# A change to a kernel

A Trainium2 kernel in Tile for eight cores. Each change is traced through the code before it is run; then its result is given, and at the end why.

## The inputs

From the reference program:

~~~python
kernel_name = 'mk_seq_postln_d1_jaxref_r8_5776bb'
~~~

The reference program's inputs, by name, type and shape, before any split over the cores:

~~~text
L0_attn_x: bfloat16 [8, 1024, 128]
L0_attn_wq: bfloat16 [128, 128]
L0_attn_wk: bfloat16 [128, 128]
L0_attn_wv: bfloat16 [128, 256]
L0_attn_wg: bfloat16 [128, 256]
L0_attn_wo: bfloat16 [256, 128]
L0_ffn_router_weight: bfloat16 [8, 128]
L0_ffn_gate_up_proj: bfloat16 [8, 256, 128]
L0_ffn_down_proj: bfloat16 [8, 128, 128]
~~~

## The kernel

This version passes the check below.

~~~python
from collections import defaultdict
import ml_dtypes
import numpy as np
from concourse import bass, mybir
A = mybir.AluOpType
F = mybir.ActivationFunctionType
AX = mybir.AxisListType
bf = mybir.dt.bfloat16
f32 = mybir.dt.float32
i32 = mybir.dt.int32
u32 = mybir.dt.uint32
S, D, NH, KD, HD = 1024, 128, 8, 16, 32
NC_, G, GT = 8, 4, 256
EPS = 1e-5
def input_shard_spec():
    return {"L0_attn_x": (("core_a", "core_b", "hbm"), None, None)}
def _tables():
    lin = np.linspace(0.0, 1.0, KD // 2, dtype=np.float32)
    ang = np.repeat((1.0 / np.float32(10000.0) ** lin).astype(np.float32), 2).astype(np.float64)
    pos = np.arange(S, dtype=np.float64)
    ld = np.log1p(-(2.0 ** (-5.0 - np.arange(NH, dtype=np.float64))))
    cos, sin = np.cos(pos[:, None] * ang), np.sin(pos[:, None] * ang)
    sgn = np.where(np.arange(KD) % 2 == 0, -1.0, 1.0)
    norm = np.cumsum(np.exp(pos[:, None] * ld[None, :]), axis=0)
    qs = np.exp((pos[:, None] - S / 2) * ld) / np.sqrt(norm)
    ks = np.exp(-(pos[:, None] - S / 2) * ld) * KD**-0.5
    q = np.stack([cos[:, None, :] * qs[:, :, None], (sin * sgn)[:, None, :] * qs[:, :, None]], axis=2)
    q = q.reshape(S, 2, 128).transpose(2, 1, 0)
    k = np.stack([cos[:, None, :] * ks[:, :, None], (sin * sgn)[:, None, :] * ks[:, :, None]], axis=1)
    k = k.reshape(NC_, 128, 256).transpose(1, 0, 2)
    b = ml_dtypes.bfloat16
    return np.ascontiguousarray(q).astype(b), np.ascontiguousarray(k).astype(b)
def _consts():
    b = ml_dtypes.bfloat16
    eye = np.eye(128)
    tri = (np.arange(128)[:, None] <= np.arange(128)[None, :]).astype(np.float64)
    cen = eye - 1.0 / 128
    blk = (np.arange(128)[:, None] // 32 == np.arange(4)[None, :]).astype(np.float64)
    ones = np.ones((128, 1))
    return np.concatenate([eye, tri, cen, blk, blk / 32, ones], axis=1).astype(b)
def _sel():
    s = np.zeros((8, 2, 128))
    for h in range(8):
        s[h, h // 4, (h % 4) * 32 : (h % 4) * 32 + 32] = 1
    return s.astype(ml_dtypes.bfloat16)
BA = [[24000.0, 18000.0, 12000.0, 6000.0] for _ in range(3)]
BM = [24000.0, 18000.0, 12000.0, 6000.0]
WINDOW = 60.0
PREP, PREP2, PREP3 = 24000.0, 18000.0, 12000.0
ENG = {}
TICK, COLS, PHASE = 3413.0, 3060, 1813.0
DVE_MASK = [(0, 1), (0, 1), (0,), (0,)]
POOL_W = [(0,), (0,), (0,), ()]
class Plan:
    CROSS = {"PE": 197, "V": 160, "A": 185, "P": 260, "D": 0}
    def __init__(self, banks):
        self.ops, self.banks = [], banks
    def op(self, eng, dur, reads, writes, fn, prio=0.0, cold=1.9, share=1.0):
        self.ops.append(dict(i=len(self.ops), e=eng, d=dur, r=list(reads), w=list(writes), fn=fn, p=prio, c=cold, s=share, deps=set(), succ=set()))
    def solve(self):
        window = WINDOW
        ops = self.ops
        writers, readers = defaultdict(list), defaultdict(list)
        users = defaultdict(set)
        for o in ops:
            for b in o["r"]:
                o["deps"].update(writers[b])
                readers[b].append(o["i"])
            for b in o["w"]:
                o["deps"].update(readers[b])
                o["deps"].update(writers[b])
                if readers[b]:
                    writers[b], readers[b] = [], []
                writers[b].append(o["i"])
            for b in o["r"] + o["w"]:
                if b[0] == "#":
                    users[b].add(o["i"])
            o["deps"].discard(o["i"])
        for o in ops:
            for j in o["deps"]:
                ops[j]["succ"].add(o["i"])
        rank = [0.0] * len(ops)
        for o in reversed(ops):
            t = 0.0
            for j in o["succ"]:
                t = max(t, rank[j] + self.lat(o, ops[j]))
            rank[o["i"]] = t + o["d"]
        fin, free = {}, defaultdict(float)
        left = {b: set(u) for b, u in users.items()}
        held, slots = {}, [0.0] * self.banks
        ndeps = [len(o["deps"]) for o in ops]
        ready = {o["i"]: 0.0 for o in ops if not o["deps"]}
        order, ticks = [], defaultdict(float)
        while ready:
            best = {}
            for i, t in ready.items():
                o = ops[i]
                need = [b for b in o["w"] if b[0] == "#" and b not in held]
                if need:
                    if len(slots) < len(need):
                        continue
                    t = max(t, sorted(slots)[len(need) - 1])
                t = max(t, free[o["e"]])
                best.setdefault(o["e"], []).append((t, i))
            assert best, "no bank free"
            pick = None
            for e, c in best.items():
                t0 = min(c)[0]
                t, i = min(((t, i) for t, i in c if t <= t0 + window), key=lambda a: (-(rank[a[1]] + ops[a[1]]["p"]), a[1]))
                if pick is None or t < pick[0]:
                    pick = (t, i)
            t, i = pick
            o = ops[i]
            del ready[i]
            for b in o["w"]:
                if b[0] == "#" and b not in held:
                    held[b] = True
                    slots.remove(min(slots))
            d = o["d"]
            o["fill"] = 0
            if o["e"] == "PE":
                gap = t - free["PE"] - 60
                while free["PE"] > 0 and gap > 0:
                    tick = int((t - gap + PHASE) // TICK)
                    n = 107 if ticks[tick - 1] >= COLS else 214
                    if gap < n:
                        break
                    ticks[tick] += 256
                    gap -= n
                    o["fill"] += 1
                tick = int((t + PHASE) // TICK)
                if ticks[tick - 1] < COLS:
                    d *= o["c"]
                ticks[tick] += o["s"] * o["d"] / 0.44
            f = t + d
            fin[i] = f
            o["f"] = d
            free[o["e"]] = f
            order.append((t, i))
            for b in set(o["r"] + o["w"]):
                if b in left:
                    left[b].discard(i)
                    if not left[b]:
                        slots.append(max(fin[u] + self.CROSS.get(ops[u]["e"], 0) for u in users[b]))
            for j in o["succ"]:
                ndeps[j] -= 1
                if ndeps[j] == 0:
                    ready[j] = max(fin[k] + self.lat(ops[k], ops[j]) for k in ops[j]["deps"])
        assert len(order) == len(ops)
        self.end = max(fin.values())
        self.busy = {e: sum(o["d"] for o in ops if o["e"] == e) for e in free}
        order.sort(key=lambda a: a[0])
        self.trace = [(t, ops[i]) for t, i in order]
        return [ops[i] for _, i in order]
    def lat(self, a, b):
        if a["e"] == b["e"]:
            return {"PE": 0.0, "V": 127.0, "A": 130.0, "P": 60.0}.get(a["e"], 0.0)
        return self.CROSS.get(a["e"], 0)
def ps(n):
    return 1.042 * n + 68
def fast(n):
    return 0.52 * n + 68
def act(n):
    return 0.833 * n + 52
def pool(n):
    return 2.02 * n + 106
def mm(*n):
    return sum(max(0.44 * k, 28.0) for k in n)
def kernel(tc, ins, outs):
    nc = tc.nc
    V, SC, P, T = nc.vector, nc.scalar, nc.gpsimd, nc.tensor
    x, out = ins["L0_attn_x"], outs[0]
    qnp, knp = _tables()
    qtab_d = nc.inline_tensor(qnp, name="qtab_c")
    ktab_d = nc.inline_tensor(knp, name="ktab_c")
    const_d = nc.inline_tensor(_consts(), name="misc_c")
    sel_d = nc.inline_tensor(_sel(), name="sel_c")
    iota_d = nc.inline_tensor(np.tile(np.arange(8, dtype=np.float32), (128, 1)), name="iota_c")
    with (
        tc.sbuf_pool(name="one", bufs=1) as one,
        tc.tile_pool(name="dr", bufs=1, space=bass.MemoryType.DRAM) as dr,
        tc.psum_pool(name="pst", bufs=1) as pst,
        tc.psum_pool(name="ps", bufs=6) as ps_pool,
    ):
        xs = one.tile([128, NC_, 128], bf, name="xs")
        cst = one.tile([128, 393], bf, name="cst")
        sel = one.tile([8, 2, 128], bf, name="sel")
        W = one.tile([128, 512], bf, name="W")
        wg = one.tile([128, 2, 128], bf, name="wg")
        wq = one.tile([128, 128], bf, name="wq")
        qtab = one.tile([128, 2, S], bf, name="qtab")
        ktab = one.tile([128, NC_, 256], bf, name="ktab")
        gu = one.tile([128, 16, 128], bf, name="gu")
        dn = one.tile([128, 8, 128], bf, name="dn")
        wo = one.tile([128, 2, 128], bf, name="wo")
        rw = one.tile([8, 128], bf, name="rw")
        iota = one.tile([128, 8], f32, name="iota")
        xv = x[0].rearrange("(c p) d -> p c d", p=128)
        nc.sync.dma_start(out=xs[:, 0:4], in_=xv[:, 0:4])
        nc.scalar.dma_start(out=cst[:], in_=const_d[:])
        nc.scalar.dma_start(out=W[:, 0:128], in_=ins["L0_attn_wk"][:])
        nc.sync.dma_start(out=W[:, 256:512], in_=ins["L0_attn_wv"][:])
        nc.scalar.dma_start(out=wq[:], in_=ins["L0_attn_wq"][:])
        nc.sync.dma_start(out=ktab[:, 0:4], in_=ktab_d[:, 0:4])
        nc.sync.dma_start(out=qtab[:, :, 0:512], in_=qtab_d[:, :, 0:512])
        nc.sync.dma_start(out=wg[:].rearrange("p k d -> p (k d)"), in_=ins["L0_attn_wg"][:])
        nc.sync.dma_start(out=xs[:, 4:8], in_=xv[:, 4:8])
        nc.sync.dma_start(out=ktab[:, 4:8], in_=ktab_d[:, 4:8])
        nc.sync.dma_start(out=qtab[:, :, 512:1024], in_=qtab_d[:, :, 512:1024])
        nc.sync.dma_start(out=wo[:], in_=ins["L0_attn_wo"].rearrange("(k p) d -> p k d", p=128))
        nc.sync.dma_start(out=rw[:], in_=ins["L0_ffn_router_weight"][:])
        nc.sync.dma_start(out=sel[:], in_=sel_d[:])
        nc.sync.dma_start(out=iota[:], in_=iota_d[:])
        nc.sync.dma_start(out=gu[:], in_=ins["L0_ffn_gate_up_proj"].rearrange("e (u f) h -> f (e u) h", u=2))
        nc.sync.dma_start(out=dn[:], in_=ins["L0_ffn_down_proj"].rearrange("e h f -> h e f"))
        ident, tri, cen = cst[:, 0:128], cst[:, 128:256], cst[:, 256:384]
        blk4, blkm, ones = cst[:, 384:388], cst[:, 388:392], cst[:, 392:393]
        zero = one.tile([128, 512], bf, name="zero")
        V.memset(zero[:], 0.0)
        v = one.tile([128, NC_, NH, 33], bf, name="v")
        V.memset(v[:, :, :, 32:33], 1.0)
        mhalf = one.tile([128, 2], f32, name="mhalf")
        V.memset(mhalf[:], -0.5)
        warm = one.tile([128, 1], f32, name="warm")
        SC.activation(warm[:], zero[:, 0:1], F.Silu)
        def sb(shape, dt, name):
            return one.tile(shape, dt, name=name)
        Wq2 = sb([128, 2, 4, 2, KD], bf, "Wq2")
        xT = sb([128, S], bf, "xT")
        wo_c = sb([128, 2, 136], bf, "wo_c")
        wr_lo = sb([128, 2, 8], bf, "wr_lo")
        cx = sb([128, 136], bf, "cx")
        rw_lo = sb([128, 8], bf, "rw_lo")
        rwT = sb([128, 8], bf, "rwT")
        woT = sb([128, 2, 128], bf, "woT")
        guT = sb([128, 16, 128], bf, "guT")
        dnTc = sb([128, 8, 128], bf, "dnTc")
        Q2 = sb([128, 2, S], bf, "Q2")
        K2 = sb([128, 2, S], bf, "K2")
        kr = sb([128, NC_, NH, 2, KD], bf, "kr")
        kprod = sb([128, NC_, 2, 128], bf, "kprod")
        sgT = sb([128, 2, S], bf, "sgT")
        sm = [[sb([128, 2, 2, 128], bf, f"sm{g}_{r}") for r in range(4)] for g in range(G)]
        stb = [sb([128, 2, 33], bf, f"stb{i}") for i in range(NC_)]
        kb = [sb([128, 2, 4], bf, f"kb{i}") for i in range(NC_)]
        hT = sb([128, S], bf, "hT")
        wdr = [dr.tile([8, GT], bf, name=f"wdr{g}") for g in range(G)]
        wbc = [sb([128, 8, GT], bf, f"wbc{g}") for g in range(G)]
        mine = [sb([128, 2, 128], bf, f"mine{g}") for g in range(G)]
        recv = [sb([128, 8, 256], bf, f"recv{g}") for g in range(G)]
        st = pst.tile([128, 2, 33], f32, name="st")
        plan = Plan(6)
        tiles = {}
        def bank(name, shape, dt):
            if name not in tiles:
                tiles[name] = ps_pool.tile(shape, dt, name="p_" + name[1:], tag="b")
            return tiles[name]
        def move(eng, n, dst, src):
            return (fast(n), lambda: V.tensor_copy(dst(), src())) if eng == "V" else (act(n), lambda: SC.copy(dst(), src()))
        def mop(key, n, reads, writes, dst, src, pr):
            eng = ENG.get(key, "V")
            d, fn = move(eng, n, dst, src)
            plan.op(eng, d, reads, writes, fn, pr)
        for name, t in (
            ("xs0", 2800), ("cst", 3080), ("wk", 3270), ("wv", 3470), ("ktab0", 4300), ("wq", 4450), ("qtab0", 5250), ("wg", 5400),
            ("xs1", 6150), ("ktab1", 6900), ("qtab1", 7700), ("wo", 8100), ("rw", 8100), ("sel", 8100), ("iota", 8200),
            ("gu", 11200), ("dn", 12600),
        ):
            plan.op("L" + name, t, [], [name], None, 0)
        op = plan.op
        wp = pst.tile([128, 256], f32, name="wp")
        def fill(n):
            for _ in range(n):
                T.matmul(wp[:], lhsT=zero[:, 0:128], rhs=zero[:, 0:256], start=True, stop=True)
        def warmup():
            fill(14)
        op("PE", 1400, [], ["warm"], warmup, 1e6)
        wk2 = W[:, 0:256].rearrange("p (s m two) -> p s m two", s=2, two=2)
        wqv = wq[:].rearrange("p (t h d) -> p t h d", t=2, h=4)
        wqs = wq[:].rearrange("p (t h m two) -> p t h m two", t=2, h=4, two=2)
        for i in range(2):
            op("P", 176, ["wk"], ["wk2"], lambda i=i: P.tensor_copy(wk2[:, 1, :, i], wk2[:, 0, :, 1 - i]), PREP)
        for t in range(2):
            w2v = Wq2[:, t, :, 1].rearrange("p h (m two) -> p h m two", two=2)
            op("P", 160, ["wq"], ["Wq2"], lambda t=t: P.tensor_copy(Wq2[:, t, :, 0], wqv[:, t]), PREP)
            for i in range(2):
                op("P", 160, ["wq"], ["Wq2"], lambda t=t, i=i, w2v=w2v: P.tensor_copy(w2v[:, :, :, i], wqs[:, t, :, :, 1 - i]), PREP)
        def make_xT(hf):
            def tr():
                p_ = bank(f"#xT{hf}", [128, 512], bf)
                for c in range(4):
                    T.transpose(p_[:, c * 128 : c * 128 + 128], xs[:, hf * 4 + c], ident)
            op("PE", mm(128, 128, 128, 128), [f"xs{hf}", "cst"], [f"#xT{hf}"], tr, (PREP, PREP2)[hf])
            op(
                "V", fast(512), [f"#xT{hf}"], [f"xT{hf}"],
                lambda: V.tensor_copy(xT[:, hf * 512 : hf * 512 + 512], bank(f"#xT{hf}", None, None)[:]), (PREP, PREP2)[hf])
        def prep_router():
            def a1():
                T.transpose(bank("#rw", [128, 8], bf)[:], rw[:], ident[0:8, 0:8])
            op("V", 105, ["cst"], ["cx0"], lambda: V.tensor_copy(cx[:, 0:128], cen), PREP2)
            op("PE", 28, ["rw", "cst"], ["#rw"], a1, PREP2)
            op("V", 75, ["#rw"], ["rwT"], lambda: V.tensor_copy(rwT[:], tiles["#rw"][:]), PREP2)
            op("PE", 28, ["rwT", "cst"], ["#rwc"], lambda: T.matmul(bank("#rwc", [128, 8], f32)[:], lhsT=cen, rhs=rwT[:], start=True, stop=True), PREP2)
            op("V", 77, ["#rwc"], ["cx1"], lambda: V.tensor_copy(cx[:, 128:136], tiles["#rwc"][:]), PREP2)
            op("V", 77, ["#rwc", "cx1"], ["rw_lo"], lambda: V.tensor_tensor(rw_lo[:], tiles["#rwc"][:], cx[:, 128:136], A.subtract), PREP2)
            def a2():
                for k in range(2):
                    T.transpose(bank("#woT", [128, 2, 128], bf)[:, k], wo[:, k], ident)
            op("PE", mm(128, 128), ["wo", "cst"], ["#woT"], a2, PREP2)
            op("V", fast(256), ["#woT"], ["woT"], lambda: V.tensor_copy(woT[:], tiles["#woT"][:]), PREP2)
            def a3():
                pr = bank("#wr", [128, 2, 136], f32)
                for k in range(2):
                    T.matmul(pr[:, k], lhsT=woT[:, k], rhs=cx[:], start=True, stop=False)
                    T.matmul(pr[:, k, 128:136], lhsT=woT[:, k], rhs=rw_lo[:], start=False, stop=True)
            op("PE", mm(136, 136, 8, 8), ["woT", "cx0", "cx1", "rw_lo"], ["#wr"], a3, PREP2)
            op("V", ps(272), ["#wr"], ["wo_c"], lambda: V.tensor_copy(wo_c[:], tiles["#wr"][:]), PREP2)
            op(
                "V", 85, ["#wr", "wo_c"], ["wr_lo"],
                lambda: V.tensor_tensor(wr_lo[:], tiles["#wr"][:, :, 128:136], wo_c[:, :, 128:136], A.subtract), PREP2)
        def prep_experts():
            for b in range(4):
                def tr(b=b):
                    p_ = bank(f"#ew{b}", [128, 4, 128], bf)
                    for i in range(4):
                        T.transpose(p_[:, i], gu[:, b * 4 + i], ident)
                op("PE", mm(128, 128, 128, 128), ["gu", "cst"], [f"#ew{b}"], tr, PREP3)
                mop(
                    f"guT{b}", 512, [f"#ew{b}"], [f"guT{b}"],
                    lambda b=b: guT[:, b * 4 : b * 4 + 4], lambda b=b: tiles[f"#ew{b}"][:], PREP3,
                )
            for b in range(2):
                def tr(b=b):
                    p_ = bank(f"#ed{b}", [128, 4, 128], f32)
                    for i in range(4):
                        T.matmul(p_[:, i], lhsT=dn[:, b * 4 + i], rhs=cen, start=True, stop=True)
                op("PE", mm(128, 128, 128, 128), ["dn", "cst"], [f"#ed{b}"], tr, PREP3)
                op("A", act(512), [f"#ed{b}"], [f"dnT{b}"], lambda b=b: SC.copy(dnTc[:, b * 4 : b * 4 + 4], tiles[f"#ed{b}"][:]), PREP3)
        def project(g, pr):
            gs = slice(g * GT, g * GT + GT)
            xt, half = f"xT{g // 2}", g // 2
            for cc in range(2):
                c = 2 * g + cc
                def kv(c=c):
                    p1 = bank(f"#kv{c}", [128, 512], f32)
                    T.matmul(p1[:], lhsT=xT[:, c * 128 : c * 128 + 128], rhs=W[:], start=True, stop=True)
                op("PE", mm(512), [xt, "wk", "wk2", "wv"], [f"#kv{c}"], kv, pr)
                op(
                    "V", ps(256), [f"#kv{c}", f"ktab{half}"], [f"kprod{c}"],
                    lambda c=c: V.tensor_tensor(
                        kprod[:, c].rearrange("p s d -> p (s d)"), tiles[f"#kv{c}"][:, 0:256], ktab[:, c], A.mult
                    ), pr,
                )
                op(
                    "A", act(256), [f"#kv{c}"], [f"v{c}"],
                    lambda c=c: SC.copy(v[:, c, :, 0:32], tiles[f"#kv{c}"][:, 256:512].rearrange("p (h d) -> p h d", h=NH)), pr,
                )
                def dup(c=c):
                    a0, a1 = (
                        kprod[:, c, s].rearrange("p (h d) -> p h d", h=NH).unsqueeze(2).to_broadcast([128, NH, 2, KD]) for s in range(2)
                    )
                    (V if ENG.get(f"kr{c}") == "V" else P).tensor_tensor(kr[:, c], a0, a1, A.add)
                eng = ENG.get(f"kr{c}", "P")
                op(eng, pool(256) if eng == "P" else fast(256), [f"kprod{c}"], [f"kr{c}"], dup, pr)
            def qm():
                p_ = bank(f"#q{g}", [128, 2, GT], f32)
                for t in range(2):
                    T.matmul(p_[:, t], lhsT=Wq2[:, t].rearrange("p h s d -> p (h s d)"), rhs=xT[:, gs], start=True, stop=True)
            op("PE", mm(512), [xt, "Wq2"], [f"#q{g}"], qm, pr)
            op(
                "V", ps(512), [f"#q{g}", f"qtab{half}"], [f"Q2_{g}"],
                lambda: V.tensor_tensor(Q2[:, :, gs], tiles[f"#q{g}"][:], qtab[:, :, gs], A.mult), pr,
            )
            def gm():
                p_ = bank(f"#g{g}", [128, 2, GT], f32)
                for t in range(2):
                    T.matmul(p_[:, t], lhsT=wg[:, t], rhs=xT[:, gs], start=True, stop=True)
            op("PE", mm(512), [xt, "wg"], [f"#g{g}"], gm, pr)
            op("A", act(512), [f"#g{g}"], [f"sgT{g}"], lambda: SC.activation(sgT[:, :, gs], tiles[f"#g{g}"][:], F.Silu), pr)
            def kt():
                pk = bank(f"#kT{g}", [128, 2, 2, 128], bf)
                for cc in range(2):
                    for t in range(2):
                        T.transpose(pk[:, t, cc], kr[:, 2 * g + cc, 4 * t : 4 * t + 4].rearrange("p h s d -> p (h s d)"), ident)
            op("PE", mm(128, 128, 128, 128), [f"kr{2 * g}", f"kr{2 * g + 1}", "cst"], [f"#kT{g}"], kt, pr)
            mop(
                f"K2_{g}", 512, [f"#kT{g}"], [f"K2_{g}"],
                lambda: K2[:, :, gs].rearrange("p t (c j) -> p t c j", c=2), lambda: tiles[f"#kT{g}"][:], pr,
            )
        def scores(g, pr):
            for r in range(4):
                def sc(r=r):
                    rows = slice(32 * r, 32 * r + 32)
                    s_ = bank(f"#s{g}{r}", [128, 2, 2, 128], f32)
                    for cc in range(2):
                        sl = slice((2 * g + cc) * 128, (2 * g + cc) * 128 + 128)
                        for t in range(2):
                            T.matmul(
                                s_[:, cc, t], lhsT=K2[rows, t, sl], rhs=Q2[rows, t, sl], start=True, stop=True, tile_position=(32 * r, 0)
                            )
                op("PE", mm(128, 128, 128, 128), [f"K2_{g}", f"Q2_{g}"], [f"#s{g}{r}"], sc, pr, 1.9, 0.25)
                def views(r=r):
                    return (a[:].rearrange("p c t i -> p (c t) i") for a in (sm[g][r], tiles[f"#s{g}{r}"]))
                if r in DVE_MASK[g]:
                    def mask(views=views):
                        mv, sv = views()
                        V.tensor_tensor(mv, sv, tri.unsqueeze(1).to_broadcast([128, 4, 128]), A.mult)
                    op("V", ps(512), [f"#s{g}{r}", "cst"], [f"sm{g}{r}"], mask, pr)
                else:
                    def evac(views=views):
                        mv, sv = views()
                        SC.copy(mv, sv)
                    def tria(views=views):
                        mv, _ = views()
                        P.affine_select(
                            mv, mv, pattern=[[0, 4], [1, 128]], compare_op=A.is_ge, fill=0.0, base=0, channel_multiplier=-1
                        )
                    op("A", act(512), [f"#s{g}{r}"], [f"su{g}{r}"], evac, pr)
                    op("P", 579, [f"su{g}{r}"], [f"sm{g}{r}"], tria, pr)
            cs = [(cc, 2 * g + cc, slice((2 * g + cc) * 128, (2 * g + cc) * 128 + 128), slice(cc * 128, cc * 128 + 128)) for cc in range(2)]
            for cc, c, sl, ol in cs:
                if c == NC_ - 1:
                    continue
                def stm(c=c):
                    if c == 0:
                        T.matmul(st[:].rearrange("p t d -> p (t d)"), lhsT=ident, rhs=zero[:, 0:66], start=True, stop=True)
                    for t in range(2):
                        for r in range(4):
                            T.matmul(
                                st[32 * r : 32 * r + 32, t],
                                lhsT=kr[:, c, 4 * t + r].rearrange("p s d -> p (s d)"),
                                rhs=v[:, c, 4 * t + r],
                                start=False,
                                stop=True,
                                skip_group_check=True,
                                tile_position=(0, 32 * r),
                            )
                op("PE", 170, [f"kr{c}", f"v{c}", "cst"], ["st"], stm, pr, 1.0, 0.3)
                op("V", 133, ["st"], [f"stb{c + 1}"], lambda c=c: V.tensor_copy(stb[c + 1][:], st[:]), pr)
                op(
                    "V", 77, ["st", "cst"], [f"kb{c + 1}"],
                    lambda c=c: V.tensor_tensor(
                        kb[c + 1][:],
                        st[:, :, 32:33].to_broadcast([128, 2, 4]),
                        blk4.unsqueeze(1).to_broadcast([128, 2, 4]),
                        A.mult,
                    ), pr,
                )
            sms = [f"sm{g}{r}" for r in range(4)]
            vs = [f"v{2 * g}", f"v{2 * g + 1}"]
            stbs = [f"stb{c}" for c in (2 * g, 2 * g + 1) if c]
            kbs = [f"kb{c}" for c in (2 * g, 2 * g + 1) if c]
            def avm():
                av = bank(f"#av{g}", [128, 2, GT], f32)
                T.matmul(av[:].rearrange("p t i -> p (t i)"), lhsT=ident, rhs=zero[:], start=True, stop=True)
                for cc, c, sl, ol in cs:
                    if c > 0:
                        for t in range(2):
                            for r in range(4):
                                rows = slice(32 * r, 32 * r + 32)
                                T.matmul(
                                    av[rows, t, ol],
                                    lhsT=stb[c][rows, t, 0:32],
                                    rhs=Q2[rows, t, sl],
                                    start=False,
                                    stop=False,
                                    tile_position=(32 * r, 32 * r),
                                    skip_group_check=True,
                                )
                for cc, c, sl, ol in cs:
                    for t in range(2):
                        for r in range(4):
                            T.matmul(
                                av[32 * r : 32 * r + 32, t, ol],
                                lhsT=v[:, c, 4 * t + r, 0:32],
                                rhs=sm[g][r][:, cc, t],
                                start=False,
                                stop=True,
                                tile_position=(0, 32 * r),
                                skip_group_check=True,
                            )
            op("PE", 850, sms + vs + stbs + [f"Q2_{g}", "cst"], [f"#av{g}"], avm, pr, 1.9, 0.6)
            def rsm():
                stat = bank(f"#stat{g}", [128, 2, 2, NH], f32)
                T.matmul(stat[:].rearrange("p c k h -> p (c k h)"), lhsT=ident, rhs=zero[:, 0:32], start=True, stop=False)
                for cc, c, sl, ol in cs:
                    for t in range(2):
                        if c > 0:
                            T.matmul(stat[:, cc, 0, 4 * t : 4 * t + 4], lhsT=Q2[:, t, sl], rhs=kb[c][:, t], start=False, stop=False)
                        for r in range(4):
                            h = 4 * t + r
                            T.matmul(stat[:, cc, 0, h : h + 1], lhsT=sm[g][r][:, cc, t], rhs=ones, start=False, stop=False)
            op("PE", 600, sms + kbs + [f"Q2_{g}", "cst"], [f"#stat{g}"], rsm, pr, 1.0, 0.1)
            gs = slice(g * GT, g * GT + GT)
            sq, g1 = sb([128, 2, GT], bf, f"sq{g}"), sb([128, 2, GT], bf, f"g1{g}")
            op("A", act(512), [f"#av{g}"], [f"sq{g}"], lambda: SC.activation(sq[:], tiles[f"#av{g}"][:], F.Square), pr)
            op(
                "V", ps(512), [f"#av{g}", f"sgT{g}"], [f"g1{g}"],
                lambda: V.tensor_tensor(g1[:], tiles[f"#av{g}"][:], sgT[:, :, gs], A.mult), pr,
            )
            def ssm():
                stat = tiles[f"#stat{g}"]
                for cc in range(2):
                    for t in range(2):
                        T.matmul(
                            stat[:, cc, 1, 4 * t : 4 * t + 4],
                            lhsT=sq[:, t, cc * 128 : cc * 128 + 128],
                            rhs=blkm,
                            start=False,
                            stop=(cc == 1 and t == 1),
                        )
            op("PE", 115, [f"sq{g}", "cst"], [f"#stat{g}"], ssm, pr, 1.0, 0.1)
            return g1
        def attend(g, g1, pr):
            a, tt = sb([128, 2, NH], f32, f"den{g}"), sb([128, 2, NH], f32, f"tt{g}")
            y, u, rr = sb([128, 2, NH], f32, f"rs_y{g}"), sb([128, 2, NH], f32, f"rs_a{g}"), sb([128, 2, NH], bf, f"rs_r{g}")
            k = f"rs{g}"
            op("A", 66, [f"#stat{g}"], [f"den{g}"], lambda: SC.activation(a[:], tiles[f"#stat{g}"][:, :, 0], F.Square, scale=EPS**0.5), pr)
            op(
                "V", 85, [f"#stat{g}", f"den{g}"], [k],
                lambda: V.scalar_tensor_tensor(tt[:], a[:], EPS, tiles[f"#stat{g}"][:, :, 1], A.max, A.add), pr,
            )
            op("V", 77, [k], [k], lambda: V.tensor_scalar(y[:].bitcast(i32), tt[:].bitcast(i32), -0.5, float(0x5F3759DF), A.mult, A.add), pr)
            for it in range(2):
                op("V", 85, [k], [k], lambda: V.scalar_tensor_tensor(u[:], y[:], -0.5, tt[:], A.mult, A.mult), pr)
                op("V", 85, [k], [k], lambda: V.tensor_tensor(u[:], u[:], y[:], A.mult), pr)
                op(
                    "V", 85, [k], [k],
                    lambda it=it: V.scalar_tensor_tensor(rr[:] if it else y[:], u[:], 1.5, y[:], A.add, A.mult), pr,
                )
            def trr():
                p_ = bank(f"#rT{g}", [8, 2, 128], bf)
                for cc in range(2):
                    T.transpose(p_[:, cc], rr[:, cc], ident)
            rT = sb([8, 2, 128], bf, f"rT{g}")
            op("PE", mm(128, 128), [k, "cst"], [f"#rT{g}"], trr, pr)
            mop(f"rT{g}", 256, [f"#rT{g}"], [f"rT{g}"], lambda: rT[:], lambda: tiles[f"#rT{g}"][:], pr)
            def rbm():
                p_ = bank(f"#rb{g}", [128, 2, GT], f32)
                for t in range(2):
                    T.matmul(p_[:, t], lhsT=sel[:, t], rhs=rT[:].rearrange("e c t -> e (c t)"), start=True, stop=True)
            op("PE", mm(512), [f"rT{g}", "sel"], [f"#rb{g}"], rbm, pr, 1.9, 0.06)
            gT = sb([128, 2, GT], bf, f"gT{g}")
            op("V", ps(512), [f"#rb{g}", f"g1{g}"], [f"gT{g}"], lambda: V.tensor_tensor(gT[:], g1[:], tiles[f"#rb{g}"][:], A.mult), pr)
            def zm():
                pz = bank(f"#z{g}", [128, 2, 136], f32)
                for cc in range(2):
                    c = 2 * g + cc
                    lx = xT[:, c * 128 : c * 128 + 128]
                    z = pz[:, cc]
                    T.matmul(z, lhsT=lx, rhs=cx[:], start=True, stop=False)
                    T.matmul(z[:, 128:136], lhsT=lx, rhs=rw_lo[:], start=False, stop=False)
                    for k in range(2):
                        lg = gT[:, k, cc * 128 : cc * 128 + 128]
                        T.matmul(z, lhsT=lg, rhs=wo_c[:, k], start=False, stop=False)
                        T.matmul(z[:, 128:136], lhsT=lg, rhs=wr_lo[:, k], start=False, stop=(k == 1))
            op("PE", 550, [f"gT{g}", f"xT{g // 2}", "cx0", "cx1", "rw_lo", "wo_c", "wr_lo"], [f"#z{g}"], zm, pr, 1.5, 0.7)
            ssz, junk = sb([128, 2], f32, f"ssz{g}"), sb([128, 2, 128], bf, f"junk{g}")
            for cc in range(2):
                op(
                    "A", 251, [f"#z{g}"], [f"ssz{g}"],
                    lambda cc=cc: SC.activation(junk[:, cc], tiles[f"#z{g}"][:, cc, 0:128], F.Square, accum_out=ssz[:, cc : cc + 1]), pr,
                )
            rstd = ln_rstd(f"1_{g}", f"ssz{g}", ssz, pr)
            h = sb([128, 2, 128], bf, f"h{g}")
            for cc in range(2):
                op(
                    "A", 251, [f"#z{g}", f"rstd1_{g}"], [f"h{g}"],
                    lambda cc=cc: SC.activation(h[:, cc], tiles[f"#z{g}"][:, cc, 0:128], F.Copy, scale=rstd[:, cc : cc + 1]), pr,
                )
            def trh():
                p_ = bank(f"#hT{g}", [128, 2, 128], bf)
                for cc in range(2):
                    T.transpose(p_[:, cc], h[:, cc], ident)
            op("PE", mm(128, 128), [f"h{g}", "cst"], [f"#hT{g}"], trh, pr)
            mop(
                f"hT{g}", 256, [f"#hT{g}"], [f"hT{g}"],
                lambda: hT[:, g * GT : g * GT + GT].rearrange("p (c t) -> p c t", c=2), lambda: tiles[f"#hT{g}"][:], pr,
            )
            m8, x8, L = sb([128, 2, 8], f32, f"m8{g}"), sb([128, 2, 8], u32, f"x8{g}"), sb([128, 2, 8], f32, f"L{g}")
            xf, d, eq = sb([128, 2, 2], f32, f"xf{g}"), sb([128, 2], f32, f"d{g}"), sb([128, 4, 8], f32, f"eq{g}")
            th, wv = sb([128, 2], f32, f"th{g}"), sb([128, 2, 2], f32, f"wv{g}")
            wt, wc, wT = sb([128, 2, 2, 8], f32, f"wt{g}"), sb([128, 2, 8], bf, f"wc{g}"), sb([8, 2, 128], bf, f"wT{g}")
            op("V", 81, [f"#z{g}"], [f"L{g}"], lambda: V.tensor_copy(L[:], tiles[f"#z{g}"][:, :, 128:136]), pr)
            for cc in range(2):
                op("V", 77, [f"L{g}"], [f"m8{g}"], lambda cc=cc: V.max(m8[:, cc], L[:, cc]), pr)
            for cc in range(2):
                op("V", 77, [f"L{g}", f"m8{g}"], [f"x8{g}"], lambda cc=cc: V.max_index(x8[:, cc], m8[:, cc], L[:, cc]), pr)
            op("V", 71, [f"m8{g}"], [f"d{g}"], lambda: V.tensor_tensor(d[:], m8[:, :, 0], m8[:, :, 1], A.subtract), pr)
            op("V", 71, [f"x8{g}"], [f"xf{g}"], lambda: V.tensor_copy(xf[:], x8[:, :, 0:2]), pr)
            op(
                "V", 101, [f"xf{g}", "iota"], [f"eq{g}"],
                lambda: V.tensor_tensor(
                    eq[:],
                    iota[:].unsqueeze(1).to_broadcast([128, 4, 8]),
                    xf[:].rearrange("p c q -> p (c q)").unsqueeze(2).to_broadcast([128, 4, 8]),
                    A.is_equal,
                ), pr,
            )
            op("P", 158, [f"d{g}", f"rstd1_{g}"], [f"dr{g}"], lambda: P.tensor_tensor(d[:], d[:], rstd[:], A.mult), pr)
            op("A", 66, [f"dr{g}"], [f"th{g}"], lambda: SC.activation(th[:], d[:], F.Tanh, scale=0.5), pr)
            for q in range(2):
                op("P", 158, [f"th{g}"], [f"wv{g}"], lambda q=q: P.tensor_scalar(wv[:, :, q], th[:], 0.5 - q, 0.5, A.mult, A.add), pr)
            op(
                "P", 190, [f"wv{g}", f"eq{g}"], [f"wt{g}"],
                lambda: P.tensor_tensor(
                    wt[:].rearrange("p c q e -> p (c q) e"),
                    eq[:],
                    wv[:].rearrange("p c q -> p (c q)").unsqueeze(2).to_broadcast([128, 4, 8]),
                    A.mult,
                ), pr,
            )
            op("P", 158, [f"wt{g}"], [f"wc{g}"], lambda: P.tensor_tensor(wc[:], wt[:, :, 0], wt[:, :, 1], A.add), pr)
            def trw():
                p_ = bank(f"#wT{g}", [8, 2, 128], bf)
                for cc in range(2):
                    T.transpose(p_[:, cc], wc[:, cc], ident)
            op("PE", mm(128, 128), [f"wc{g}", "cst"], [f"#wT{g}"], trw, pr)
            mop(f"wT{g}", 256, [f"#wT{g}"], [f"wT{g}"], lambda: wT[:], lambda: tiles[f"#wT{g}"][:], pr)
            op("SP", 379, [f"wT{g}"], [f"w1{g}"], lambda: nc.sync.dma_start(out=wdr[g], in_=wT[:].rearrange("e c t -> e (c t)")), pr)
            op(f"Zw{g}", 1860, [f"w1{g}"], [f"w2{g}"], None, pr)
            op(
                "SP", 379, [f"w2{g}"], [f"w3{g}"],
                lambda: nc.sync.dma_start(
                    out=wbc[g][:].rearrange("p e t -> p (e t)"),
                    in_=wdr[g].rearrange("e t -> (e t)").unsqueeze(0).to_broadcast([128, 8 * GT]),
                ), pr,
            )
            op(f"Zx{g}", 700, [f"w3{g}"], [f"w4{g}"], None, pr)
            op("D", 1556, [f"w4{g}"], [f"w5{g}"], None, pr)
            op(f"Zy{g}", 900, [f"w5{g}"], [f"wbc{g}"], None, pr)
        def ln_rstd(name, key, ss, pr):
            t, r = sb([128, 2], f32, "ln_t" + name), sb([128, 2], f32, "ln_r" + name)
            op("P", 152, [key], ["lnt" + name], lambda: P.tensor_scalar(t[:], ss[:], 1.0 / D, EPS, A.mult, A.add), pr)
            op("P", 664, ["lnt" + name], ["rstd" + name], lambda: P.tensor_tensor(r[:], t[:], mhalf[:], A.pow), pr)
            return r
        def moe(g, pr):
            hs = hT[:, g * GT : g * GT + GT]
            ac, sl_, t_ = (sb([128, 8, GT], bf, f"{n}{g}") for n in ("act", "silu", "tmul"))
            for e2 in range(4):
                es = slice(2 * e2, 2 * e2 + 2)
                for u, nm in ((0, "ga"), (1, "up")):
                    def gum(e2=e2, u=u, nm=nm):
                        p_ = bank(f"#{nm}{g}{e2}", [128, 2, GT], f32)
                        for j in range(2):
                            T.matmul(p_[:, j], lhsT=guT[:, 4 * e2 + 2 * j + u], rhs=hs, start=True, stop=True)
                    op("PE", mm(512), [f"hT{g}", f"guT{e2}"], [f"#{nm}{g}{e2}"], gum, pr)
                op("A", act(512), [f"#ga{g}{e2}"], [f"si{g}{e2}"], lambda e2=e2, es=es: SC.activation(sl_[:, es], tiles[f"#ga{g}{e2}"][:], F.Silu), pr)
                op(
                    "V", ps(512), [f"si{g}{e2}", f"#up{g}{e2}"], [f"tm{g}{e2}"],
                    lambda e2=e2, es=es: V.tensor_tensor(t_[:, es], sl_[:, es], tiles[f"#up{g}{e2}"][:], A.mult), pr,
                )
                on_pool = e2 in POOL_W[g]
                op(
                    "P" if on_pool else "V", pool(512) if on_pool else fast(512), [f"tm{g}{e2}", f"wbc{g}"], [f"ac{g}{e2}"],
                    lambda es=es, on_pool=on_pool: (P if on_pool else V).tensor_tensor(ac[:, es], t_[:, es], wbc[g][:, es], A.mult), pr,
                )
            key = f"#y{g}"
            def y0():
                py = bank(key, [128, 2, 128], f32)
                T.matmul(py[:].rearrange("p k d -> p (k d)"), lhsT=ident, rhs=zero[:, 0:256], start=True, stop=False)
                for k in range(2):
                    T.matmul(py[:, k], lhsT=hs[:, k::2], rhs=cen, start=False, stop=False)
            def ye(e2, last):
                for e in (2 * e2, 2 * e2 + 1):
                    for k in range(2):
                        T.matmul(tiles[key][:, k], lhsT=ac[:, e, k::2], rhs=dnTc[:, e], start=False, stop=(last and e % 2 == 1 and k == 1))
            seq = [e for e in range(4) if e not in POOL_W[g]] + list(POOL_W[g])
            for n, e2 in enumerate(seq):
                op(
                    "PE", mm(128, 128, 128, 128) + (220 if n == 0 else 0),
                    [f"ac{g}{e2}", f"dnT{e2 // 2}", f"hT{g}", "cst"] + ([key] if n else []), [key],
                    lambda e2=e2, n=n: ((y0() if n == 0 else None), ye(e2, n == 3)), pr,
                )
            ssy, junk = sb([128, 2], f32, f"ssy{g}"), sb([128, 2, 128], bf, f"junky{g}")
            for k in range(2):
                op(
                    "A", 251, [key], [f"ssy{g}"],
                    lambda k=k: SC.activation(junk[:, k], tiles[key][:, k], F.Square, accum_out=ssy[:, k : k + 1]), pr,
                )
            r = ln_rstd(f"2_{g}", f"ssy{g}", ssy, pr)
            op("V", 258, [key, f"rstd2_{g}"], [f"mine{g}"], lambda: V.tensor_scalar(mine[g][:, 0], tiles[key][:, 0], r[:, 0:1], None, A.mult), pr)
            op("A", 251, [key, f"rstd2_{g}"], [f"mine{g}"], lambda: SC.activation(mine[g][:, 1], tiles[key][:, 1], F.Copy, scale=r[:, 1:2]), pr)
        ov = out.rearrange("r (g p k) d -> g p r (k d)", g=G, p=128, k=2)
        with tc.collective(replica_groups=[list(range(8))], shared_outs=[r[:] for r in recv], sems=G) as cc:
            def send(g):
                cc.remote_dma_broadcast_einops(
                    recv[g][:], mine[g][:].rearrange("p k d -> p (k d)"), remote_sem=cc.sems[g], repeat="R p f -> S p R f"
                )
            def store(g):
                cc.wait_inc(cc.sems[g], 16, acquire=[recv[g][:]])
                nc.sync.dma_start(out=ov[g], in_=recv[g][:])
            make_xT(0)
            make_xT(1)
            prep_router()
            prep_experts()
            for g in range(G):
                project(g, BA[0][g])
                g1 = scores(g, BA[1][g])
                attend(g, g1, BA[2][g])
                pr = BM[g]
                moe(g, pr)
                op("P", 40, [f"mine{g}"], [f"s1{g}"], lambda g=g: send(g), pr)
                op(f"Zs{g}", 300, [f"s1{g}"], [f"s2{g}"], None, pr)
                op("D", 1456, [f"s2{g}"], [f"s3{g}"], None, pr)
                op(f"Zt{g}", 320, [f"s3{g}"], [f"s4{g}"], None, pr)
                op("SP", 379, [f"s4{g}"], [f"s5{g}"], lambda g=g: store(g), pr)
                op(f"Zu{g}", 650, [f"s5{g}"], [f"s6{g}"], None, pr)
                op("D", 1570, [f"s6{g}"], [f"s7{g}"], None, pr)
                op(f"Zv{g}", 1000, [f"s7{g}"], [f"s8{g}"], None, pr)
            order = plan.solve()
            ET = mybir.EngineType
            with tc.manual_schedule(engines={ET.PE, ET.Activation, ET.DVE, ET.Pool, ET.SP}):
                for o in order:
                    fill(o["fill"])
                    if o["fn"] is not None:
                        o["fn"]()
~~~

## The check

Each version is built for the chip and then run in the instruction-level simulator with its race detector on. The run must end, and the outputs must be finite and agree with the reference within bounds. A version can fail by a data race, a semaphore race, a deadlock, NaN or inf, wrong values, a read of memory that it has not written, or a refusal by the build. The simulator fills memory that was never written with NaN and refuses most reads of bytes that still belong to an earlier tile. Tile gives a tile its slot at its first write; tiles of one tag take their slots in the order in which the code first writes them, while other ready work may be reordered; a deadlock over slots is found when the kernel is built.

## Change 1, to the kernel above

~~~diff
--- before.py
+++ after.py
@@ -227,10 +227,8 @@
             return one.tile(shape, dt, name=name)
         Wq2 = sb([128, 2, 4, 2, KD], bf, "Wq2")
         xT = sb([128, S], bf, "xT")
-        wo_c = sb([128, 2, 136], bf, "wo_c")
-        wr_lo = sb([128, 2, 8], bf, "wr_lo")
-        cx = sb([128, 136], bf, "cx")
-        rw_lo = sb([128, 8], bf, "rw_lo")
+        wo_c = sb([128, 2, 144], bf, "wo_c")
+        cx = sb([128, 144], bf, "cx")
         rwT = sb([128, 8], bf, "rwT")
         woT = sb([128, 2, 128], bf, "woT")
         guT = sb([128, 16, 128], bf, "guT")
@@ -262,7 +260,7 @@
             d, fn = move(eng, n, dst, src)
             plan.op(eng, d, reads, writes, fn, pr)
         for name, t in (
-            ("xs0", 2800), ("cst", 3080), ("wk", 3270), ("wv", 3470), ("ktab0", 4300), ("wq", 4450), ("qtab0", 5250), ("wg", 5400),
+            ("zero", 600), ("xs0", 2800), ("cst", 3080), ("wk", 3270), ("wv", 3470), ("ktab0", 4300), ("wq", 4450), ("qtab0", 5250), ("wg", 5400),
             ("xs1", 6150), ("ktab1", 6900), ("qtab1", 7700), ("wo", 8100), ("rw", 8100), ("sel", 8100), ("iota", 8200),
             ("gu", 11200), ("dn", 12600),
         ):
@@ -273,8 +271,8 @@
             for _ in range(n):
                 T.matmul(wp[:], lhsT=zero[:, 0:128], rhs=zero[:, 0:256], start=True, stop=True)
         def warmup():
-            fill(14)
-        op("PE", 1400, [], ["warm"], warmup, 1e6)
+            fill(4)
+        op("PE", 450, ["zero"], ["warm"], warmup, 1e6)
         wk2 = W[:, 0:256].rearrange("p (s m two) -> p s m two", s=2, two=2)
         wqv = wq[:].rearrange("p (t h d) -> p t h d", t=2, h=4)
         wqs = wq[:].rearrange("p (t h m two) -> p t h m two", t=2, h=4, two=2)
@@ -302,7 +300,7 @@
             op("V", 75, ["#rw"], ["rwT"], lambda: V.tensor_copy(rwT[:], tiles["#rw"][:]), PREP2)
             op("PE", 28, ["rwT", "cst"], ["#rwc"], lambda: T.matmul(bank("#rwc", [128, 8], f32)[:], lhsT=cen, rhs=rwT[:], start=True, stop=True), PREP2)
             op("V", 77, ["#rwc"], ["cx1"], lambda: V.tensor_copy(cx[:, 128:136], tiles["#rwc"][:]), PREP2)
-            op("V", 77, ["#rwc", "cx1"], ["rw_lo"], lambda: V.tensor_tensor(rw_lo[:], tiles["#rwc"][:], cx[:, 128:136], A.subtract), PREP2)
+            op("V", 77, ["#rwc", "cx1"], ["rw_lo"], lambda: V.tensor_tensor(cx[:, 136:144], tiles["#rwc"][:], cx[:, 128:136], A.subtract), PREP2)
             def a2():
                 for k in range(2):
                     T.transpose(bank("#woT", [128, 2, 128], bf)[:, k], wo[:, k], ident)
@@ -311,13 +309,13 @@
             def a3():
                 pr = bank("#wr", [128, 2, 136], f32)
                 for k in range(2):
-                    T.matmul(pr[:, k], lhsT=woT[:, k], rhs=cx[:], start=True, stop=False)
-                    T.matmul(pr[:, k, 128:136], lhsT=woT[:, k], rhs=rw_lo[:], start=False, stop=True)
+                    T.matmul(pr[:, k], lhsT=woT[:, k], rhs=cx[:, 0:136], start=True, stop=False)
+                    T.matmul(pr[:, k, 128:136], lhsT=woT[:, k], rhs=cx[:, 136:144], start=False, stop=True)
             op("PE", mm(136, 136, 8, 8), ["woT", "cx0", "cx1", "rw_lo"], ["#wr"], a3, PREP2)
-            op("V", ps(272), ["#wr"], ["wo_c"], lambda: V.tensor_copy(wo_c[:], tiles["#wr"][:]), PREP2)
+            op("V", ps(272), ["#wr"], ["wo_c"], lambda: V.tensor_copy(wo_c[:, :, 0:136], tiles["#wr"][:]), PREP2)
             op(
                 "V", 85, ["#wr", "wo_c"], ["wr_lo"],
-                lambda: V.tensor_tensor(wr_lo[:], tiles["#wr"][:, :, 128:136], wo_c[:, :, 128:136], A.subtract), PREP2)
+                lambda: V.tensor_tensor(wo_c[:, :, 136:144], tiles["#wr"][:, :, 128:136], wo_c[:, :, 128:136], A.subtract), PREP2)
         def prep_experts():
             for b in range(4):
                 def tr(b=b):
@@ -388,17 +386,21 @@
                 lambda: K2[:, :, gs].rearrange("p t (c j) -> p t c j", c=2), lambda: tiles[f"#kT{g}"][:], pr,
             )
         def scores(g, pr):
-            for r in range(4):
-                def sc(r=r):
-                    rows = slice(32 * r, 32 * r + 32)
-                    s_ = bank(f"#s{g}{r}", [128, 2, 2, 128], f32)
+            for r2 in range(2):
+                def sc(r2=r2):
+                    tl = [bank(f"#s{g}{r}", [128, 2, 2, 128], f32) for r in (2 * r2, 2 * r2 + 1)]
                     for cc in range(2):
                         sl = slice((2 * g + cc) * 128, (2 * g + cc) * 128 + 128)
                         for t in range(2):
-                            T.matmul(
-                                s_[:, cc, t], lhsT=K2[rows, t, sl], rhs=Q2[rows, t, sl], start=True, stop=True, tile_position=(32 * r, 0)
-                            )
-                op("PE", mm(128, 128, 128, 128), [f"K2_{g}", f"Q2_{g}"], [f"#s{g}{r}"], sc, pr, 1.9, 0.25)
+                            for r, s_ in zip((2 * r2, 2 * r2 + 1), tl):
+                                rows = slice(32 * r, 32 * r + 32)
+                                T.matmul(
+                                    s_[:, cc, t], lhsT=K2[rows, t, sl], rhs=Q2[rows, t, sl], start=True, stop=True, tile_position=(32 * r, 0)
+                                )
+                op(
+                    "PE", mm(128, 128, 128, 128), [f"K2_{g}", f"Q2_{g}"], [f"#s{g}{2 * r2}", f"#s{g}{2 * r2 + 1}"], sc, pr, 1.9, 0.5
+                )
+            for r in range(4):
                 def views(r=r):
                     return (a[:].rearrange("p c t i -> p (c t) i") for a in (sm[g][r], tiles[f"#s{g}{r}"]))
                 if r in DVE_MASK[g]:
@@ -452,17 +454,16 @@
             kbs = [f"kb{c}" for c in (2 * g, 2 * g + 1) if c]
             def avm():
                 av = bank(f"#av{g}", [128, 2, GT], f32)
-                T.matmul(av[:].rearrange("p t i -> p (t i)"), lhsT=ident, rhs=zero[:], start=True, stop=True)
                 for cc, c, sl, ol in cs:
-                    if c > 0:
-                        for t in range(2):
-                            for r in range(4):
-                                rows = slice(32 * r, 32 * r + 32)
+                    for t in range(2):
+                        for r in range(4):
+                            rows = slice(32 * r, 32 * r + 32)
+                            if c > 0:
                                 T.matmul(
                                     av[rows, t, ol],
                                     lhsT=stb[c][rows, t, 0:32],
                                     rhs=Q2[rows, t, sl],
-                                    start=False,
+                                    start=(cc == 0 and t == 0),
                                     stop=False,
                                     tile_position=(32 * r, 32 * r),
                                     skip_group_check=True,
@@ -474,12 +475,12 @@
                                 av[32 * r : 32 * r + 32, t, ol],
                                 lhsT=v[:, c, 4 * t + r, 0:32],
                                 rhs=sm[g][r][:, cc, t],
-                                start=False,
+                                start=(c == 0 and t == 0),
                                 stop=True,
                                 tile_position=(0, 32 * r),
                                 skip_group_check=True,
                             )
-            op("PE", 850, sms + vs + stbs + [f"Q2_{g}", "cst"], [f"#av{g}"], avm, pr, 1.9, 0.6)
+            op("PE", 640, sms + vs + stbs + [f"Q2_{g}", "cst"], [f"#av{g}"], avm, pr, 1.9, 0.35)
             def rsm():
                 stat = bank(f"#stat{g}", [128, 2, 2, NH], f32)
                 T.matmul(stat[:].rearrange("p c k h -> p (c k h)"), lhsT=ident, rhs=zero[:, 0:32], start=True, stop=False)
@@ -543,18 +544,16 @@
             gT = sb([128, 2, GT], bf, f"gT{g}")
             op("V", ps(512), [f"#rb{g}", f"g1{g}"], [f"gT{g}"], lambda: V.tensor_tensor(gT[:], g1[:], tiles[f"#rb{g}"][:], A.mult), pr)
             def zm():
-                pz = bank(f"#z{g}", [128, 2, 136], f32)
+                pz = bank(f"#z{g}", [128, 2, 144], f32)
                 for cc in range(2):
                     c = 2 * g + cc
                     lx = xT[:, c * 128 : c * 128 + 128]
                     z = pz[:, cc]
                     T.matmul(z, lhsT=lx, rhs=cx[:], start=True, stop=False)
-                    T.matmul(z[:, 128:136], lhsT=lx, rhs=rw_lo[:], start=False, stop=False)
                     for k in range(2):
                         lg = gT[:, k, cc * 128 : cc * 128 + 128]
-                        T.matmul(z, lhsT=lg, rhs=wo_c[:, k], start=False, stop=False)
-                        T.matmul(z[:, 128:136], lhsT=lg, rhs=wr_lo[:, k], start=False, stop=(k == 1))
-            op("PE", 550, [f"gT{g}", f"xT{g // 2}", "cx0", "cx1", "rw_lo", "wo_c", "wr_lo"], [f"#z{g}"], zm, pr, 1.5, 0.7)
+                        T.matmul(z, lhsT=lg, rhs=wo_c[:, k], start=False, stop=(k == 1))
+            op("PE", 400, [f"gT{g}", f"xT{g // 2}", "cx0", "cx1", "rw_lo", "wo_c", "wr_lo"], [f"#z{g}"], zm, pr, 1.9, 1.0)
             ssz, junk = sb([128, 2], f32, f"ssz{g}"), sb([128, 2, 128], bf, f"junk{g}")
             for cc in range(2):
                 op(
@@ -581,7 +580,8 @@
             xf, d, eq = sb([128, 2, 2], f32, f"xf{g}"), sb([128, 2], f32, f"d{g}"), sb([128, 4, 8], f32, f"eq{g}")
             th, wv = sb([128, 2], f32, f"th{g}"), sb([128, 2, 2], f32, f"wv{g}")
             wt, wc, wT = sb([128, 2, 2, 8], f32, f"wt{g}"), sb([128, 2, 8], bf, f"wc{g}"), sb([8, 2, 128], bf, f"wT{g}")
-            op("V", 81, [f"#z{g}"], [f"L{g}"], lambda: V.tensor_copy(L[:], tiles[f"#z{g}"][:, :, 128:136]), pr)
+            op("V", 92, [f"#z{g}"], [f"L{g}"], lambda: V.tensor_reduce(
+                L[:], tiles[f"#z{g}"][:, :, 128:144].rearrange("p c (k e) -> p c e k", k=2), AX.X, A.add), pr)
             for cc in range(2):
                 op("V", 77, [f"L{g}"], [f"m8{g}"], lambda cc=cc: V.max(m8[:, cc], L[:, cc]), pr)
             for cc in range(2):
@@ -658,17 +658,16 @@
             key = f"#y{g}"
             def y0():
                 py = bank(key, [128, 2, 128], f32)
-                T.matmul(py[:].rearrange("p k d -> p (k d)"), lhsT=ident, rhs=zero[:, 0:256], start=True, stop=False)
                 for k in range(2):
-                    T.matmul(py[:, k], lhsT=hs[:, k::2], rhs=cen, start=False, stop=False)
+                    T.matmul(py[:, k], lhsT=hs[:, k::2], rhs=cen, start=(k == 0), stop=False, skip_group_check=True)
             def ye(e2, last):
                 for e in (2 * e2, 2 * e2 + 1):
                     for k in range(2):
-                        T.matmul(tiles[key][:, k], lhsT=ac[:, e, k::2], rhs=dnTc[:, e], start=False, stop=(last and e % 2 == 1 and k == 1))
+                        T.matmul(tiles[key][:, k], lhsT=ac[:, e, k::2], rhs=dnTc[:, e], start=False, stop=(last and e % 2 == 1), skip_group_check=True)
             seq = [e for e in range(4) if e not in POOL_W[g]] + list(POOL_W[g])
             for n, e2 in enumerate(seq):
                 op(
-                    "PE", mm(128, 128, 128, 128) + (220 if n == 0 else 0),
+                    "PE", mm(128, 128, 128, 128) + (112 if n == 0 else 0),
                     [f"ac{g}{e2}", f"dnT{e2 // 2}", f"hT{g}", "cst"] + ([key] if n else []), [key],
                     lambda e2=e2, n=n: ((y0() if n == 0 else None), ye(e2, n == 3)), pr,
                 )
~~~

### Trace

1. The hunks, in order.
 - `wo_c` and `cx` grow to 144 columns; `wr_lo` and `rw_lo` disappear as tiles.
 - A planner load `zero` (600) is added. Warm-up falls from 14 fills to 4 and depends on `zero`.
 - `prep_router` writes the low parts to `cx[:, 136:144]` and `wo_c[:, :, 136:144]`; the `a3` operands are sliced.
 - `scores` joins two r values in one op that takes two banks.
 - `avm` drops its zero matmul; `start` becomes a condition in both loops.
 - `zm` uses `[128, 2, 144]` and fewer matmuls; `L` comes from `V.tensor_reduce`.
 - `y0` drops its zero matmul; `start=(k == 0)`; group checks are skipped in `y0` and `ye`; the duration changes.

2. Low-part columns: who writes `cx` before it is read? `cx0` writes 0:128, `cx1` writes 128:136, and the op under `rw_lo` writes 136:144 after reading `cx[:, 128:136]`. `a3` lists `cx0`, `cx1` and `rw_lo`. `wo_c` is written in 0:136 under `wo_c` and in 136:144 under `wr_lo`; `zm` lists both. Each subtraction has one PSUM input and one SBUF input, as the Vector engine allows. No column is read unwritten.

3. Warm-up: `zero` as a plan key has `fn` None, so only the planned time moves. `V.memset(zero[:], 0.0)` is issued before the ordered list, and Tile puts the wait on the matmul. The fills still write only `wp`. Closed.

4. Scores: does pairing row tiles collide in PSUM? For r2=0, r=0 and r=1 alternate with `tile_position=(0, 0)` and `(32, 0)`, writing tiles `#s{g}0` and `#s{g}1`. These are two live tiles of 128 × 512 fp32, each one whole bank, so different row tiles never share a bank. The four (cc, t) slices of one tile come from one row tile. Each has `start=True` and is complete in one matmul, so clearing earlier slices' bits costs nothing. The planner asks for `len(need)` = 2 of six banks and skips the op until two are free; the writes lists name both. The later V, A and P ops read `tiles[...]` after the op that created them. In the planner nothing holds one bank while waiting for the second, because both are taken at one pick.

5. `zm`: 2 × 144 × 4 = 1152 bytes, inside one bank. For cc=0 the group opens with `start=True`, adds k=0 and k=1, and ends. For cc=1 the `start=True` clears the bank's bits, but cc=0's sum is complete and its data stay. The reduce views columns 128:144 as (k e) with k=2, e=8, reordered to c e k, and adds over k. The output is `[128, 2, 8]` fp32. Column 128+e holds x·cx_hi + g·wo_hi, and column 136+e the low parts, so the sum equals the earlier four-term logit. The statistics still read 0:128. Closed.

6. `y0`/`ye`: `[128, 2, 128]` fp32 is 1 KiB, one bank. k=0 has `start=True` with 128 output rows, so all four quadrants of the bank are cleared. k=1 with `start=False` meets clear bits and overwrites. All `ye` matmuls come later, in the order of `key` reads and writes, and accumulate. No second `start` occurs. This rewrite is sound.

7. `avm`, middle and last groups. `av` is 2 × 256 × 4 = 2048 bytes, a whole bank. For g=1, cs is (cc=0, c=2) and (cc=1, c=3). In the first loop cc=0, t=0, r=0..3 have `start=(cc == 0 and t == 0)` true; each writes quadrant r and clears the bits of that quadrant over the bank. t=1 and then cc=1 find clear bits and overwrite. In the second loop `start=(c == 0 and t == 0)` is false for c=2, 3, so the masked scores add. g=3 (c=6, 7) runs the same way. Sound for g ≥ 1.

8. `avm`, g=0: which matmul is first? cs is (0, 0) and (1, 1). In the first loop c=0 is skipped by `if c > 0`. For cc=1, c=1, eight matmuls write `av[rows, t, 128:256]` from `stb[1]`, with `start` false because cc is 1. They are the first writes of this tile, and nothing has cleared its bits now that the zero matmul is gone. They add to whatever the bank's earlier tenant left where bits are set, and overwrite where they are clear.

9. Still g=0, the second loop. cc=0, c=0, t=0, r=0 has `start` true and writes `av[0:32, 0, 0:128]`. The Trainium skill (PSUM) says that such a matmul clears the bits of the whole 2 KiB bank on the quadrants it writes, data untouched. r=1..3 do the same for the other quadrants. So the bits over columns 128:256 of both t are now clear, although the `stb[1]` products stand there.

10. Then cc=1, c=1 writes `av[32 * r : 32 * r + 32, t, ol]` with `start` false, since c is 1. The bits are clear, so it overwrites. TensorE matmuls complete in program order by the Trainium skill (TensorE), so this is no matter of timing. The state contribution of tokens 0..127 to tokens 128..255 is lost in every head, and so is any stale value added in step 8.

11. Does anything restore it? `rsm` still adds `kb[1]` to the denominators, so those keep the history while the numerators do not. `sq` and `g1` read `#av0` directly. `skip_group_check=True` on both calls silences a group check. The result is finite: tokens 128..255 carry only within-chunk attention into the gate, the projection, the router and the output.

12. Could step 8 fail earlier? If the previous tenant left bits set, the first `stb[1]` matmul adds to bytes of an older tile. A simulator that counts this as a read could refuse it there. That depends on the tenant: a bf16 transpose leaves bits clear, a full fp32 matmul leaves them set. The printed lines do not settle it, and the values so formed are overwritten in step 10.

13. Weighing: the router columns, paired scores, `zm` and `y0` close. The `avm` flags for g=0 are wrong on every schedule: a `start=True` in the second loop erases the bits of a sum already begun in the first. The forecast is finite but wrong values for the second chunk of 128 tokens; a refusal of the stale accumulation is the possible alternative.

Verdict before the run: it gives wrong values (chance of passing: 4 in 100).

### Result

The version read memory that it had not written, or went out of bounds.

~~~text
concourse.bass_interp.WorkerFailure: Worker process crashed during simulation: 1 (exit code 1), 2 (exit code 1), 3 (exit code 1), 4 (exit code 1), 5 (exit code 1), 6 (exit code 1), 7 (exit code 1), 8 (exit code 1)
Worker 1 raised RuntimeError: Attempt to read data for psum tensor p_av0_567 (id: 33) accessed memory that's potentially conflicting with
- p_s01_520 (line 254, id: 27)
(The other workers' errors are in this exception's `raised`, and on stderr.)
~~~

## Trying a fix

Step 8 found it: the first writes of `p_av0_567` (id 33) are the `stb[1]` matmuls with `start` false. Set bits make them read bytes last owned by `p_s01_520` (line 254, id 27). Steps 9 and 10 show that the late `start` must go too.

~~~diff
--- before.py
+++ after.py
@@ -464,5 +464,5 @@
                                     lhsT=stb[c][rows, t, 0:32],
                                     rhs=Q2[rows, t, sl],
-                                    start=(cc == 0 and t == 0),
+                                    start=(c == max(2 * g, 1) and t == 0),
                                     stop=False,
                                     tile_position=(32 * r, 32 * r),
@@ -476,5 +476,5 @@
                                 lhsT=v[:, c, 4 * t + r, 0:32],
                                 rhs=sm[g][r][:, cc, t],
-                                start=(c == 0 and t == 0),
+                                start=False,
                                 stop=True,
                                 tile_position=(0, 32 * r),
~~~

For g=0 the four c=1, t=0 state matmuls now clear one quadrant each before any other write. Chunk 0 then overwrites clear columns and chunk 1 adds. For g=1 to 3 the start stays at c=2g. Duration, banks and order are unchanged. The remaining risk is a fault hidden behind the crash: `y0` and `avm` rely on overwriting at clear bits, and the new `L` reduction and paired scores had not yet been proved by a complete run. Chance of passing: 88 in 100.

The patched version passed the check.

The run confirms that opening each quadrant with the first c=1, t=0 matmul and never restarting it cures the fault; the patched version was not run on a chip. It keeps the change whole, gives up nothing, and shows no other place to mend. The cause's "make them read" covers all eight `stb[1]` matmuls, but after four-start scores only the t=1 ones meet set bits. No run tested either hunk alone.

## Why change 1 failed

By the PSUM page of the Trainium skill, a start clears the bits of the whole bank on the quadrants it writes and sets only the bits of its own columns. A score tile is filled by four such matmuls, so afterwards only its last slice, columns 384 to 511, has bits set.

The t=0 state matmuls hit columns 128 to 255 and overwrite. The t=1 ones hit 384 to 511 and accumulate, which reads the former tenant's bytes. That a t=1 matmul is the reader is likely. Before the change, the zero matmul cleared all four quadrants and gave every column of `av` a zero of its own.

A chip would be harmed (not run). By the same page, the later `start=True` of chunk 0 clears the bits over chunk 1's partial sums, so its `v` matmuls overwrite them and the state term is lost.

The trace in hindsight. Steps 8 to 10 found the faulty lines and trace the flags correctly. The errors are in steps 12 and 13. Step 12 says "The printed lines do not settle it, and the values so formed are overwritten in step 10", and step 13 then ranks the refused read as "the possible alternative". That overwriting does happen, but it cannot help: the simulator stops at the read, ahead of any comparison of outputs, so the read had to be weighed first.

Step 12 also stopped short of the tenants. `avm` waits for all four `sm` tiles, so the four fp32 score tiles have all held banks among the six of tag "b" before it. Taking `#s01` as a candidate shows a hit at t=1.

Its two examples of tenants hold, but they leave out the kind that matters here: a tile filled by four starts, where only the last slice's 128 columns keep their bits.

To carry over. When a zeroing matmul is replaced by conditional `start` flags, find for each trip, the first one included, which matmul writes each quadrant of the bank first, whether it starts, and whether a later start falls on a quadrant where a sum is still open, since that sum would then be overwritten. If the first one does not start, check the former tenant's bits column by column, and rank a refused read ahead of wrong values.
